# A change to a kernel

A Trainium2 kernel in Tile. Each change is traced through the code before it is run; then its result is given, and at the end why.

## The inputs

From the reference program:

~~~python
kernel_name = 'mk_cond_resid_d4_seqx_r2_8cd747'
~~~

The reference program's inputs, by name, type and shape:

~~~text
x: float32 [8, 512, 512]
cond_1024: float32 [8, 512]
mask_Bx1x1xS_ff0: float32 [8, 1, 1, 512]
L0_cond_w_W: float32 [1024, 1024]
L0_cond_w_b: float32 [1024]
L0_cond_wx_W: float32 [512, 512]
L0_cond_wx_b: float32 [512]
L0_cond_wh_W: float32 [512, 512]
L0_cond_wh_b: float32 [512]
L1_cond_Wx: float32 [512, 512]
L1_cond_Wh: float32 [512, 512]
L1_cond_b: float32 [512]
L2_cond_Wx: float32 [512, 512]
L2_cond_Wh: float32 [512, 512]
L2_cond_b: float32 [512]
L3_cond_c_attn_w: float32 [512, 1536]
L3_cond_c_attn_b: float32 [1536]
L3_cond_c_proj_w: float32 [512, 512]
L3_cond_c_proj_b: float32 [512]
L3_cond_uk_w: float32 [512, 512]
L3_cond_uk_b: float32 [512]
L3_cond_uv_w: float32 [512, 512]
L3_cond_uv_b: float32 [512]
~~~

## The kernel

This version passes the check below. Parts that the changes do not touch are left out, as marked.

~~~python
import math
from contextlib import ExitStack
import concourse.bass as bass
import concourse.tile as tile
from concourse import mybir
from concourse.masks import make_identity
from concourse._compat import with_exitstack
F32 = mybir.dt.float32
BF16 = mybir.dt.bfloat16
AF = mybir.ActivationFunctionType
ALU = mybir.AluOpType
AX = mybir.AxisListType
PSUM = bass.MemoryType.PSUM
P = 128
D = 512
KC = D // P
BP = 32
G = 4
OFF = (0, 2 * G + 1, 5 * G + 1)
AHEAD = G + 1
NS = 5
# ... lines 22 to 27 stand in the diff
def cond_residual_kernel(
    ctx: ExitStack,
    tc: tile.TileContext,
    x_blocks: bass.AP,
    cond: bass.AP,
    cond_t: bass.AP,
    mask: bass.AP,
    mask_t: bass.AP,
    w_w: bass.AP,
    w_b: bass.AP,
# ... lines 38 to 56 left out
):
    nc = tc.nc
    NB, _, _, B, TB = x_blocks.shape
    T = NB * TB
    NQ = T // P
    assert B * TB == P
    const = ctx.enter_context(tc.tile_pool(name="const", bufs=1))
    big = ctx.enter_context(tc.tile_pool(name="big", bufs=1))
    ident = const.tile([P, P], F32, name="ident")
    make_identity(nc, ident)
    ct = const.tile([P, KC, B], F32, name="ct")
    for j in range(KC):
# ... lines 69 to 75 stand in the diff
        wpool = rec.enter_context(tc.tile_pool(name="wrec", bufs=1))
# ... lines 77 to 90 stand in the diff
        def split(parts, w, r, sub):
            nc.scalar.copy(parts[:, 0, :], upper(w))
            sub.tensor_tensor(r, w, parts[:, 0, :], ALU.subtract)
            nc.scalar.copy(parts[:, 1, :], upper(r))
# ... lines 95 to 100 stand in the diff
            for j in range(KC):
                nc.sync.dma_start(
                    x[j * BP : (j + 1) * BP],
                    x_blocks[n].rearrange("(c a) j b t -> j a c b t", c=KC)[j],
                )
            xb[n] = xpool.tile([P, KC, TB, B], F32, tag="xb", name=f"xb{n}")
            nc.scalar.copy(xb[n].rearrange("p c t b -> p c b t"), x)
        load_x(0)
        for c in range(KC):
# ... lines 110 to 116 stand in the diff
            split(v0[:, c], w[:, 0 : 2 * D], r[:, 0 : 2 * D], nc.vector)
            split(v0o[:, c], w[:, 2 * D :], r[:, 2 * D :], nc.vector)
        load_x(1)
# ... lines 120 to 126 stand in the diff
        bias12 = wpool.tile([P, 2, KC], F32, name="bias12")
        bh = wpool.tile([P, KC], F32, name="bh")
        def load_bias(to, ap):
            for j in range(KC):
                nc.scalar.dma_start(
                    to[j * BP : (j + 1) * BP, :],
                    ap[j * P : (j + 1) * P].rearrange("(c a) -> a c", c=KC),
                )
        load_bias(bias0[:, 0:KC], w_b[0:D])
        load_bias(bias0[:, KC : 2 * KC], w_b[D:])
        load_bias(bias0[:, 2 * KC :], wx_b)
        load_bias(bh, wh_b)
        for l, ap in enumerate((b1, b2)):
            for u in range(2):
                q = 2 * l + u
                for v in range(2):
                    j = 2 * v + u
                    nc.scalar.dma_start(
                        bias12[q * BP : (q + 1) * BP, v, :],
                        ap[j * P : (j + 1) * P].rearrange("(c a) -> a c", c=KC),
                    )
        s0, s12 = [], []
        for i in range(2):
            s0.append(wpool.tile([P, 3 * KC, B, NS], F32, name=f"s0_{i}"))
            s12.append(wpool.tile([P, 2 * KC, B, NS], F32, name=f"s12_{i}"))
# ... lines 152 to 162 stand in the diff
            h12.append(wpool.tile([P, 2, KC, B, 4], F32, name=f"h12_{i}"))
            nc.vector.memset(h0[i], 0.0)
            nc.vector.memset(h12[i], 0.0)
        def part(h, i):
            return h[..., i]
        def top(h, i):
            return h.bitcast(BF16)[..., 2 * i + 1]
# ... lines 170 to 181 stand in the diff
            for l in range(2):
                nc.vector.tensor_copy(part(h12[i][:, l], 0), ct)
            for l in range(2):
                rest(nc.vector, h12[i][:, l])
        pg, raw = {}, {}
        def chunk_of(l, s):
            at = s - OFF[l] + AHEAD
            return at - at % G, at % G
        def tokens(t, c):
            return xb[t // TB][:, c, t % TB : t % TB + G, :].rearrange("p t b -> p (t b)")
# ... lines 192 to 215 left out
        def given(s, first):
# ... lines 217 to 219 left out
            i, n, ps = (0, 3, slice(0, P)) if first else (1, 2, rows_of(layers))
            to = gpool.tile([P, n * KC, G * B], F32, tag=f"raw{i}", name=f"raw{i}_{s}")
            raw[i, s] = to
            nc.vector.transpose(to[ps].rearrange("p c r -> p (c r)"), pg[i][ps])
        def place(s, layers):
# ... lines 225 to 227 left out
            if layers[0] == 0:
# ... lines 229 to 231 left out
                ):
                    bias = bias0[:, k].unsqueeze(2).to_broadcast([P, k.stop - k.start, B])
                    nc.gpsimd.tensor_tensor(to, share[:, k], bias, ALU.add)
            else:
                ps = rows_of(layers)
                bias = bias12[ps].rearrange("p v c -> p (v c)").unsqueeze(2)
# ... lines 238 to 252 left out
        def stream12(out, h, layers):
            for c in range(KC):
                for i in range(3):
                    for l in layers:
                        w = v12[:, l - 1, c, i].rearrange("p (v u n) -> p u v n", v=2, u=2)
                        for u in range(2):
                            q = 2 * (l - 1) + u
                            nc.tensor.matmul(
                                out[q * BP : (q + 1) * BP, :].rearrange("r (v n) -> r v n", v=2),
# ... lines 262 to 265 left out
        def turned(to, p):
            nc.vector.transpose(
                to[:, :, :, 0 : NS - 1], p.rearrange("p (k b i) -> p k b i", b=B, i=NS - 1)
            )
        def summed(to, parts):
# ... lines 271 to 276 stand in the diff
            later = [l for l in now if l]
            old0, new0 = h0[s % 2], h0[(s + 1) % 2]
            old12, new12 = h12[s % 2], h12[(s + 1) % 2]
            if 0 in now:
                ph = pst.tile([P, 2 * P], F32, tag="ph", name=f"ph_{s}")
                po = pst.tile([P, P], F32, tag="po", name=f"po_{s}")
                stream(ph, old0, v0, 2)
                stream(po, old0, v0o, 1)
            if 0 in given_to:
                give0(s)
            give12(s, [l for l in given_to if l])
# ... lines 288 to 293 stand in the diff
                    return sp.tile([P, n, B], F32, tag=name, name=f"{name}_{s}")
                def scan(to, q, ab):
                    to, q, ab = (x.rearrange("p c b i -> p (c b i)") for x in (to, q, ab))
# ... lines 297 to 318 stand in the diff
                place(s + 1, [l for l in nxt if l])
# ... lines 320 to 325 stand in the diff
                s_ = sp.tile([P, 2 * KC, B], F32, tag="s_", name=f"s_{s}")
                summed(s_[ps], s12[s % 2][ps])
                for l in later:
                    fr = rows_of([l])
                    for v in range(2):
                        nc.scalar.activation(
                            part(new12[v * 2 * BP : (v + 1) * 2 * BP, l - 1], 0),
                            s_[fr, v * KC : (v + 1) * KC],
                            AF.Tanh,
                        )
                rest(nc.gpsimd, new12 if len(later) == 2 else new12[:, later[0] - 1])
# ... lines 337 to 346 stand in the diff
            for s in range(-AHEAD, T + OFF[2]):
                n, at = divmod(s + AHEAD + 2 * G, TB)
# ... lines 349 to 468 stand in the diff
        nc.gpsimd.tensor_scalar(parts, upper(mb), nth[:, 0:1], None, ALU.mult)
        nc.gpsimd.tensor_tensor(r2, r1, upper(r1), ALU.subtract)
        nc.gpsimd.tensor_scalar(r1, upper(r1), nth[:, 1:2], None, ALU.mult)
# ... lines 472 to 479 stand in the diff
        nc.vector.memset(wt, 0.0)
        to = tails[b % 2]
        for m in range(NQ - 1):
            n = (m + 1) * P
            top = a2.tile([P, 2], F32, tag="top", name=f"top_{b}_{m}")
# ... lines 485 to 492 stand in the diff
            nc.gpsimd.tensor_copy(
                to[:, m + 1 :, (m + 1) * HG : (m + 2) * HG],
                ec[:, m + 1 :].unsqueeze(2).to_broadcast([P, NQ - 1 - m, HG]),
            )
        mk[b] = parts, masked, ntail, wt
    def values(b):
        p = wtile(f"pl_{b}")
# ... lines 500 to 506 stand in the diff
            return ap.rearrange("p (c i a) -> p c i a", c=KC, i=HG)
# ... lines 508 to 542 stand in the diff
                out.rearrange("(j c a) b t -> j c a b t", j=KC, c=KC)[j, c, :, b, :],
                res[j * BP : (j + 1) * BP, :],
            )
    def open_scores(g):
        b, c = divmod(g, KC)
# ... lines 548 to 554 stand in the diff
        p = p[:, 0 : NQ * HG].rearrange("p (m i) -> p m i", m=NQ)
        nc.vector.tensor_copy(simg, p)
        nleast = a2.tile([P, NQ, HG], F32, tag="nleast", name=f"nleast_{g}")
        ntail = mk[b][2].unsqueeze(2).to_broadcast([P, NQ, HG])
        nc.vector.scalar_tensor_tensor(nleast, simg, -1.0, ntail, ALU.mult, ALU.min)
        ntop = a2.tile([P, NQ, HG], F32, tag="ntop", name=f"ntop_{g}")
        den = a2.tile([P, NQ, HG], F32, tag="den", name=f"den_{g}")
        st[g] = simg, nleast, ntop, den
    def scores(g, m):
        b, c = divmod(g, KC)
        parts, masked = mk[b][0:2]
        _, nleast, ntop, den = st[g]
        n, qs = (m + 1) * P, slice(m * P, (m + 1) * P)
        pairs = []
        for h in range(0, HG, 2):
# ... lines 570 to 576 stand in the diff
            pairs.append((h, s))
        for h, s in pairs:
            nc.vector.copy_predicated(
                s[:, :, m * P : n], unseen.unsqueeze(1).to_broadcast([P, 2, P]),
                masked[:, qs].unsqueeze(1).to_broadcast([P, 2, P]),
            )
            top = a3.tile([P, 2], F32, tag="rtop", name=f"rtop_{g}_{m}_{h}")
            nc.vector.tensor_reduce(top, s[:, :, 0:n], AX.X, ALU.max)
            nc.vector.scalar_tensor_tensor(
                ntop[:, m, h : h + 2], top, -1.0, nleast[:, m, h : h + 2], ALU.mult, ALU.min
# ... lines 587 to 593 stand in the diff
        b = g // KC
        simg, _, ntop, den = st[g]
        two = a2.tile([P, 2, NQ, HG], F32, tag="two", name=f"two_{g}")
        nc.gpsimd.tensor_tensor(two[:, 0], simg, ntop, ALU.add)
        ntail = mk[b][2].unsqueeze(2).to_broadcast([P, NQ, HG])
        nc.gpsimd.tensor_tensor(two[:, 1], ntop, ntail, ALU.subtract)
        st["two", g] = two
    def shares_exp(g):
        two = st["two", g]
        nc.scalar.activation(two, two, AF.Exp)
        den, wt = st[g][3], mk[g // KC][3].unsqueeze(2).to_broadcast([P, NQ, HG])
        more = a2.tile([P, NQ, HG], F32, tag="more", name=f"more_{g}")
        nc.gpsimd.tensor_tensor(more, two[:, 1], wt, ALU.mult)
        nc.gpsimd.tensor_tensor(den, den, two[:, 0], ALU.add)
        nc.gpsimd.tensor_tensor(den, den, more, ALU.add)
    def divide(g):
        den, two = st[g][3], st["two", g]
# ... lines 611 to 621 stand in the diff
                x[:, m, (m + 1) * HG : (m + 2) * HG], two[:, 1, m], den[:, m], ALU.mult
# ... lines 623 to 633 stand in the diff
            for i in range(HG):
# ... lines 635 to 715 stand in the diff
    ("Wx1", "L1_cond_Wx"), ("Wh1", "L1_cond_Wh"), ("b1", "L1_cond_b"),
    ("Wx2", "L2_cond_Wx"), ("Wh2", "L2_cond_Wh"), ("b2", "L2_cond_b"),
    ("attn_w", "L3_cond_c_attn_w"), ("attn_b", "L3_cond_c_attn_b"),
    ("proj_w", "L3_cond_c_proj_w"), ("proj_b", "L3_cond_c_proj_b"),
    ("uk_wT", "L3_cond_uk_w"), ("uk_b", "L3_cond_uk_b"),
    ("uv_wT", "L3_cond_uv_w"), ("uv_b", "L3_cond_uv_b"),
]
def kernel(**inputs):
# ... lines 724 to 731 left out
    B, T, _ = x.shape
    TB = P // B
# ... lines 734 to 746 left out
    for name, a in laid.items():
        a = _np.ascontiguousarray(a)
        arrays[f"in_{name}_dram"] = a
        args.append(
            nc.dram_tensor(
# ... lines 752 to 754 left out
    args.append(nc.dram_tensor("out_dram", (D, B, T), F32, kind="ExternalOutput").ap())
# ... lines 756 to 759 left out
~~~

## The check

Each version is built for the chip and then run in the instruction-level simulator with its race detector on. The run must end, and the outputs must be finite and agree with the reference within bounds. A version can fail by a data race, a semaphore race, a deadlock, NaN or inf, wrong values, a read of memory that it has not written, or a refusal by the build. The simulator fills memory that was never written with NaN and refuses most reads of bytes that still belong to an earlier tile. Tile gives a tile its slot at its first write; tiles of one tag take their slots in the order in which the code first writes them, while other ready work may be reordered; a deadlock over slots is found when the kernel is built.

## Change 1, to the kernel above

~~~diff
--- before.py
+++ after.py
@@ -22,6 +22,7 @@
 HEADS = 16
 HD = D // HEADS
 HG = P // HD
+BLOCKS = [64] * 7 + [32, 16, 16]
 MASK_OUT = -10000.0
 LOWEST = -3.0e38
 @with_exitstack
@@ -69,7 +70,104 @@
         nc.sync.dma_start(
             ct[j * BP : (j + 1) * BP], cond_t.rearrange("(c a) j b -> j a c b", c=KC)[j]
         )
-    x3 = const.tile([P, KC, B, T], F32, name="x3")
+    dram = ctx.enter_context(tc.tile_pool(name="dram", bufs=1, space=bass.MemoryType.DRAM))
+    x_out = dram.tile([KC, P, B, T], F32, name="x_out")
+    qk_out = dram.tile([2, KC, P, B, T], F32, name="qk_out")
+    v_out = dram.tile([B, T, D], F32, name="v_out")
+    qscale = 1.0 / math.sqrt(HD)
+    bcol = const.tile([P, 5, KC], F32, name="bcol")
+    mt = const.tile([P, NQ, B], F32, name="mt")
+    unseen = const.tile([P, P], mybir.dt.int32, name="unseen")
+    nth = const.tile([P, 3], F32, name="nth")
+    three = const.tile([P, P], BF16, name="three")
+    ri = const.tile([BP, HG], F32, name="ri")
+    kb = const.tile([P, KC, B, HG], F32, name="kb")
+    OFFS = [m * (m + 1) // 2 * P for m in range(NQ + 1)]
+    made = {}
+    def setup_biases():
+        for i, ap in (
+            (0, attn_b[0:D]), (1, attn_b[D : 2 * D]), (3, uk_b), (4, attn_b[2 * D : 3 * D])
+        ):
+            nc.sync.dma_start(bcol[:, i, :], ap.rearrange("(c p) -> p c", p=P))
+        for j in range(KC):
+            nc.sync.dma_start(
+                bcol[j * BP : (j + 1) * BP, 2, :],
+                proj_b[j * P : (j + 1) * P].rearrange("(c a) -> a c", c=KC),
+            )
+        nc.gpsimd.tensor_scalar(bcol[:, 0, :], bcol[:, 0, :], qscale, None, ALU.mult)
+    def setup(psum, tag):
+        room_a = big.tile([P, KC * 3 * D], F32, tag="bigA", name="room_a")
+        room_b = big.tile([P, KC * 3 * D], F32, tag="bigB", name="room_b")
+        w_proj = room_a[:, 0 : KC * D].rearrange("p (k n) -> p k n", k=KC)
+        w_uku = room_b[:, 0 : 2 * KC * D].rearrange("p (i k n) -> p i k n", i=2, k=KC)
+        more = KC * D
+        vimg = room_a[0:B, more : more + D]
+        pick = room_a[0:B, more + D : more + D + B * BP].rearrange("p (b r) -> p b r", b=B)
+        small = room_a[:, more + 2 * D : more + 3 * D]
+        buv, bv = (room_a[0:B, more + i * D : more + (i + 1) * D] for i in (3, 4))
+        for j in range(KC):
+            for i, ap in enumerate((uk_wt, uv_wt)):
+                nc.sync.dma_start(
+                    w_uku[j * BP : (j + 1) * BP, i],
+                    ap.rearrange("(j c a) n -> j a c n", j=KC, c=KC)[j],
+                )
+        nc.sync.dma_start(buv, uv_b.partition_broadcast(B))
+        nc.sync.dma_start(bv, attn_b[2 * D : 3 * D].partition_broadcast(B))
+        nc.sync.dma_start(mt, mask_t)
+        for k in range(KC):
+            for c in range(KC):
+                nc.sync.dma_start(
+                    w_proj[:, k, c * P : (c + 1) * P].rearrange("p (j a) -> p j a", j=KC),
+                    proj_w[k * P : (k + 1) * P].rearrange("p (j c a) -> p j c a", j=KC, c=KC)[
+                        :, :, c
+                    ],
+                )
+        seen = small[:, 0:P]
+        nc.gpsimd.memset(seen, 0.0)
+        nc.gpsimd.affine_select(
+            out=seen, in_=seen, pattern=[[-1, P]], compare_op=ALU.is_ge, fill=1.0, base=0,
+            channel_multiplier=1,
+        )
+        nc.vector.tensor_copy(unseen, seen)
+        nc.vector.tensor_reduce(
+            nth, ident.rearrange("p (q r) -> p r q", q=KC)[:, 0:3, :], AX.X, ALU.add
+        )
+        one = small[:, P : P + 1]
+        nc.vector.tensor_reduce(one, nth, AX.X, ALU.add)
+        nc.vector.tensor_copy(three, one.to_broadcast([P, P]))
+        quad = small[:, P + HG : P + 2 * HG]
+        nc.vector.tensor_reduce(
+            quad, ident.rearrange("p (q r) -> p q r", q=HG), AX.X, ALU.add
+        )
+        nc.vector.tensor_reduce(
+            ri, ident[0:BP, 0:BP].rearrange("p (n i) -> p i n", i=HG), AX.X, ALU.add
+        )
+        nc.vector.memset(pick, 0.0)
+        nc.vector.tensor_copy(
+            pick[:, :, 0:HG], ident[0:B, 0:B].unsqueeze(2).to_broadcast([B, B, HG])
+        )
+        for c in range(KC):
+            pk = psum.tile([P, D], F32, tag=tag, name=f"pk_{c}")
+            for k in range(KC):
+                nc.tensor.matmul(
+                    pk[:, 0:B], w_uku[:, 0, k, c * P : (c + 1) * P], ct[:, k, :],
+                    start=(k == 0), stop=(k == KC - 1),
+                )
+            kimg = small[:, P + (c + 2) * B : P + (c + 3) * B]
+            nc.vector.tensor_scalar(kimg, pk[:, 0:B], bcol[:, 3, c : c + 1], None, ALU.add)
+            nc.vector.tensor_tensor(
+                kb[:, c], kimg.unsqueeze(2).to_broadcast([P, B, HG]),
+                quad.unsqueeze(1).to_broadcast([P, B, HG]), ALU.mult,
+            )
+        pi = psum.tile([P, D], F32, tag=tag, name="pi")
+        for k in range(KC):
+            nc.tensor.matmul(
+                pi[0:B, :], ct[:, k, :], w_uku[:, 1, k, :], start=(k == 0), stop=(k == KC - 1)
+            )
+        nc.vector.tensor_tensor(vimg, pi[0:B, :], buv, ALU.add)
+        nc.vector.tensor_tensor(vimg, vimg, bv, ALU.subtract)
+        nc.vector.tensor_scalar(mt, mt, LOWEST, None, ALU.max)
+        made.update(w_proj=w_proj, vimg=vimg, pick=pick, room_b=room_b)
     def rows(ap, c):
         return ap.rearrange("(j c a) n -> j c a n", j=KC, c=KC)[:, c]
     with ExitStack() as rec:
@@ -77,14 +175,18 @@
         gpool = rec.enter_context(tc.tile_pool(name="gx", bufs=2))
         xpool = rec.enter_context(tc.tile_pool(name="xb", bufs=5))
         sp = rec.enter_context(tc.tile_pool(name="step", bufs=2))
+        stg = rec.enter_context(tc.tile_pool(name="stg", bufs=1))
+        xo = rec.enter_context(tc.tile_pool(name="xo", bufs=2))
+        ev = rec.enter_context(tc.tile_pool(name="ev", bufs=2))
         pst = rec.enter_context(tc.tile_pool(name="pst", bufs=1, space=PSUM))
+        psq = rec.enter_context(tc.tile_pool(name="psq", bufs=2, space=PSUM))
         psg = rec.enter_context(tc.tile_pool(name="psg", bufs=1, space=PSUM))
         v0 = big.tile([P, KC, 3, 2 * D], BF16, tag="bigB", name="v0")
         v0o = wpool.tile([P, KC, 3, D], BF16, name="v0o")
         v12 = wpool.tile([P, 2, KC, 3, D], BF16, name="v12")
         w0x = big.tile([P, KC, 3 * D], F32, tag="bigA", name="w0x")
         w12x = wpool.tile([P, 2, KC, D], F32, name="w12x")
-        stage = x3.rearrange("p c b t -> p (c b t)").rearrange("p (c i n) -> p c i n", c=KC, i=2)
+        w_qkv = wpool.tile([P, KC, 3 * D], F32, name="w_qkv")
         def load_rows(eng, to, ap, c):
             for j in range(KC):
                 eng.dma_start(to[j * BP : (j + 1) * BP, :], rows(ap, c)[j])
@@ -95,6 +197,13 @@
             sub.tensor_tensor(parts[:, 2, :], r, parts[:, 1, :], ALU.subtract)
         def upper(ap):
             return ap.bitcast(BF16).rearrange("p (n two) -> p n two", two=2)[:, :, 1]
+        def load_qkv():
+            setup_biases()
+            for j in range(KC):
+                nc.sync.dma_start(
+                    w_qkv[j * BP : (j + 1) * BP],
+                    attn_w.rearrange("(j c a) n -> j a c n", j=KC, c=KC)[j],
+                )
         xb = {}
         def load_x(n):
             x = xpool.tile([P, KC, B, TB], F32, tag="xin", name=f"xin{n}", bufs=2)
@@ -110,7 +219,8 @@
             load_rows(nc.sync, w0x[:, c, 0 : 2 * D], w_w[0:D, :], c)
             load_rows(nc.scalar, w0x[:, c, 2 * D :], wx_w, c)
         for c in range(KC):
-            w, r = (stage[:, c, i, 0 : 3 * D] for i in range(2))
+            stage = stg.tile([P, 2, 3 * D], F32, tag="stage", name=f"stage_{c}")
+            w, r = stage[:, 0], stage[:, 1]
             load_rows(nc.sync, w[:, 0:D], wh_w, c)
             load_rows(nc.sync, w[:, D : 2 * D], w_w[D:, 0:D], c)
             load_rows(nc.scalar, w[:, 2 * D :], w_w[D:, D:], c)
@@ -120,7 +230,8 @@
         for i, (wx, wh) in enumerate(((wx1, wh1), (wx2, wh2))):
             for c in range(KC):
                 load_rows(nc.sync, w12x[:, i, c, :], wx, c)
-                w, r = (stage[:, c, k, i * D : (i + 1) * D] for k in range(2))
+                stage = stg.tile([P, 2, 3 * D], F32, tag="stage", name=f"stage_{i}_{c}")
+                w, r = stage[:, 0, 0:D], stage[:, 1, 0:D]
                 load_rows(nc.sync, w, wh, c)
                 split(v12[:, i, c], w, r, nc.gpsimd)
         bias0 = wpool.tile([P, 3 * KC], F32, name="bias0")
@@ -152,11 +263,11 @@
             nc.vector.tensor_copy(
                 s0[i][:, 0:KC, :, NS - 1], bh.unsqueeze(2).to_broadcast([P, KC, B])
             )
-        sh, gates = [], []
+        sh = []
+        gates = wpool.tile([P, KC, B, 2], F32, name="gates")
+        nc.vector.memset(gates, 0.0)
         for i in range(2):
             sh.append(wpool.tile([P, 2 * KC, B, 2], F32, name=f"sh_{i}"))
-            gates.append(wpool.tile([P, KC, B, 2], F32, name=f"gates_{i}"))
-            nc.vector.memset(gates[i], 0.0)
         h0, h12 = [], []
         for i in range(2):
             h0.append(wpool.tile([P, KC, B, 4], F32, name=f"h0_{i}"))
@@ -170,12 +281,9 @@
         def half(h, c):
             h = h[:, c].rearrange("p b i -> p (b i)").bitcast(BF16)
             return h.rearrange("p (n two) -> p n two", two=2)[:, :, 1]
-        def rest(eng, h, pairs=None):
-            first, upper0 = part(h, 0), top(h, 0)
-            if pairs is not None:
-                first, upper0 = pairs[..., 1], pairs.bitcast(BF16)[..., 3]
-            eng.tensor_tensor(part(h, 1), first, upper0, ALU.subtract)
-            eng.tensor_tensor(part(h, 2), part(h, 1), top(h, 1), ALU.subtract)
+        def rest(eng, h):
+            for i in range(2):
+                eng.tensor_tensor(part(h, i + 1), part(h, i), top(h, i), ALU.subtract)
         for i in range(2):
             nc.vector.tensor_copy(part(h0[i], 0), ct)
             rest(nc.vector, h0[i])
@@ -271,6 +379,73 @@
             nc.vector.tensor_reduce(to, parts, AX.X, ALU.add)
         def live(s):
             return [l for l in range(3) if 0 <= s - OFF[l] < T]
+        block, pieces, evict = {}, [], []
+        def place_of(t):
+            n, t0 = next((n, sum(BLOCKS[:n])) for n in range(len(BLOCKS)) if t < sum(BLOCKS[: n + 1]))
+            if t == t0:
+                block[n] = xo.tile([P, KC, B, BLOCKS[0]], F32, tag="xo", name=f"xo_{n}")
+            return packed(n)[:, :, :, t - t0]
+        def packed(n):
+            x = block[n].rearrange("p c b t -> p (c b t)")
+            return x[:, 0 : KC * B * BLOCKS[n]].rearrange("p (c b t) -> p c b t", c=KC, b=B)
+        def product(n, name, operands, width, done):
+            ps = []
+            step = min(width, 2 * P)
+            for at in range(0, width, step):
+                for k in range(KC):
+                    def piece(at=at, k=k):
+                        if not ps:
+                            ps.append(psq.tile([P, D], F32, tag="q", name=f"pq_{name}"))
+                        lhs, rhs = operands(k)
+                        nc.tensor.matmul(
+                            ps[0][:, at : at + step], lhs, rhs[:, at : at + step],
+                            start=(at == 0 and k == 0), stop=(k == KC - 1),
+                            skip_group_check=True,
+                        )
+                        if at + step == width and k == KC - 1:
+                            evict.append(lambda: done(ps[0][:, 0:width]))
+                    pieces.append(piece)
+        def finish(n):
+            t0, size = sum(BLOCKS[:n]), BLOCKS[n]
+            x = packed(n)
+            tokens = x.rearrange("p c b t -> p c (b t)")
+            for c in range(KC):
+                nc.sync.dma_start(x_out[c, :, :, t0 : t0 + size], x[:, c])
+            for c in range(KC):
+                for i in range(2):
+                    def done(p, c=c, i=i):
+                        e = ev.tile([P, D], F32, tag="e", name=f"e_{n}_{c}_{i}")
+                        nc.scalar.activation(
+                            e[:, 0 : B * size], p, AF.Identity,
+                            bias=bcol[:, i, c : c + 1], scale=(qscale, 1.0)[i],
+                        )
+                        nc.sync.dma_start(
+                            qk_out[i, c, :, :, t0 : t0 + size],
+                            e[:, 0 : B * size].rearrange("p (b t) -> p b t", b=B),
+                        )
+                    col = i * D + c * P
+                    product(
+                        n, f"{n}_{c}_{i}",
+                        lambda k, col=col: (w_qkv[:, k, col : col + P], tokens[:, k]),
+                        B * size, done,
+                    )
+            per = P // size
+            for b in range(0, B, per):
+                def done(p, b=b):
+                    e = ev.tile([P, D], F32, tag="e", name=f"ev_{n}_{b}")
+                    nc.scalar.copy(e, p)
+                    for i in range(per):
+                        nc.sync.dma_start(
+                            v_out[b + i, t0 : t0 + size, :], e[i * size : (i + 1) * size, :]
+                        )
+                product(
+                    n, f"{n}_v{b}",
+                    lambda k, b=b: (tokens[:, k, b * size : b * size + P], w_qkv[:, k, 2 * D :]),
+                    D, done,
+                )
+        def take(count):
+            for _ in range(min(count, len(pieces))):
+                pieces.pop(0)()
         def turn(s):
             now, nxt = live(s), live(s + 1)
             given_to = [l for l in range(3) if 0 <= chunk_of(l, s)[0] < T]
@@ -288,6 +463,7 @@
             if later:
                 p12 = pst.tile([P, 2 * P], F32, tag="p12", name=f"p12_{s}")
                 stream12(p12, old12, later)
+            take((1 + s % 2) if s < T else 6)
             if 0 in now:
                 parts = s0[s % 2]
                 def small(name, n=KC):
@@ -297,22 +473,20 @@
                     nc.vector.tensor_tensor_scan(to, q, ab, 0.0, ALU.mult, ALU.add)
                 so, og = small("so"), small("og")
                 mem = sp.tile([P, KC, B, 2], F32, tag="mem", name=f"mem_{s}")
-                last = sp.tile([P, KC, B, 2], F32, tag="last", name=f"last_{s}")
-                last_h = sp.tile([P, KC, B, 2], F32, tag="last_h", name=f"last_h_{s}")
+                th, keep, drop = small("th"), small("keep"), small("drop")
                 hm = sh[s % 2]
                 turned(parts[:, 0 : 2 * KC], ph)
                 summed(hm[..., 0], parts[:, 0 : 2 * KC])
-                nc.scalar.activation(gates[0][..., 1], hm[:, KC:, :, 0], AF.Sigmoid)
+                nc.scalar.activation(gates[..., 1], hm[:, KC:, :, 0], AF.Sigmoid)
                 turned(parts[:, 2 * KC : 3 * KC], po)
                 summed(so, parts[:, 2 * KC : 3 * KC])
                 nc.scalar.activation(og, so, AF.Sigmoid)
-                scan(mem, gates[0], hm[:, 0:KC])
-                nc.scalar.activation(last[..., 0], mem[..., 1], AF.Tanh)
-                nc.gpsimd.tensor_tensor(last[..., 1], og, part(old0, 0), ALU.mult)
-                nc.vector.tensor_scalar(gates[1][..., 1], og, -1.0, 1.0, ALU.mult, ALU.add)
-                scan(last_h, gates[1], last)
-                nc.scalar.copy(part(new0, 0), last_h[..., 1])
-                rest(nc.vector, new0, last_h)
+                scan(mem, gates, hm[:, 0:KC])
+                nc.scalar.activation(th, mem[..., 1], AF.Tanh)
+                nc.gpsimd.tensor_tensor(keep, og, part(old0, 0), ALU.mult)
+                nc.vector.scalar_tensor_tensor(drop, og, 1.0, th, ALU.subtract, ALU.mult)
+                nc.vector.tensor_tensor(part(new0, 0), keep, drop, ALU.subtract)
+                rest(nc.vector, new0)
             if 0 in nxt:
                 place(s + 1, [0])
             if [l for l in nxt if l]:
@@ -320,6 +494,8 @@
             if 0 in now:
                 x = xb[s // TB][:, :, s % TB, :]
                 nc.gpsimd.tensor_tensor(x, x, part(new0, 0), ALU.add)
+            while evict:
+                evict.pop(0)()
             if later:
                 ps = rows_of(later)
                 turned(s12[s % 2][ps], p12[ps])
@@ -337,10 +513,13 @@
                 for l in later:
                     t = s - OFF[l]
                     x = xb[t // TB][:, :, t % TB, :]
-                    to = x if l == 1 else x3[:, :, :, t]
+                    to = x if l == 1 else place_of(t)
                     nc.gpsimd.tensor_tensor(to, x, part(new12[:, l - 1], 0), ALU.add)
             given(s, True)
             given(s, False)
+            n = next((n for n in range(len(BLOCKS)) if s - OFF[2] + 1 == sum(BLOCKS[: n + 1])), None)
+            if n is not None:
+                finish(n)
         with tc.manual_schedule(
             engines={nc.tensor.engine, nc.vector.engine, nc.scalar.engine, nc.gpsimd.engine}
         ):
@@ -349,120 +528,49 @@
                 if at == 0 and 1 < n < NB:
                     load_x(n)
                 turn(s)
+                if s == TB:
+                    load_qkv()
+                if s == T + 1:
+                    setup(psq, "q")
+            while pieces:
+                take(2 * KC)
+                while evict:
+                    evict.pop(0)()
     ap_ = ctx.enter_context(tc.tile_pool(name="attn", bufs=1))
     a2 = ctx.enter_context(tc.tile_pool(name="attn2", bufs=2))
     a3 = ctx.enter_context(tc.tile_pool(name="attn3", bufs=3))
     pss = ctx.enter_context(tc.tile_pool(name="pss", bufs=2, space=PSUM))
     pw = ctx.enter_context(tc.tile_pool(name="pw", bufs=3, space=PSUM))
     pav = ctx.enter_context(tc.tile_pool(name="pav", bufs=1, space=PSUM))
-    OFFS = [m * (m + 1) // 2 * P for m in range(NQ + 1)]
     GROUPS = B * KC
     def wtile(name):
         return pw.tile([P, D], F32, tag="w", name=name)
-    w_qkv = big.tile([P, KC, 3 * D], F32, tag="bigA", name="w_qkv")
-    room = big.tile([P, 3 * KC * D], F32, tag="bigB", name="room")
-    w_uku = room[:, 0 : 2 * KC * D].rearrange("p (i k n) -> p i k n", i=2, k=KC)
-    w_proj = ap_.tile([P, KC, D], F32, name="w_proj")
-    for j in range(KC):
-        quad = slice(j * BP, (j + 1) * BP)
-        nc.sync.dma_start(
-            w_qkv[quad], attn_w.rearrange("(j c a) n -> j a c n", j=KC, c=KC)[j]
-        )
-        for i, ap in enumerate((uk_wt, uv_wt)):
-            nc.scalar.dma_start(
-                w_uku[quad, i], ap.rearrange("(j c a) n -> j a c n", j=KC, c=KC)[j]
-            )
-    for k in range(KC):
-        for c in range(KC):
-            nc.sync.dma_start(
-                w_proj[:, k, c * P : (c + 1) * P].rearrange("p (j a) -> p j a", j=KC),
-                proj_w[k * P : (k + 1) * P].rearrange("p (j c a) -> p j c a", j=KC, c=KC)[:, :, c],
-            )
-    qscale = 1.0 / math.sqrt(HD)
-    bcol = ap_.tile([P, 4, KC], F32, name="bcol")
-    for i, ap in ((0, attn_b[0:D]), (1, attn_b[D : 2 * D]), (3, uk_b)):
-        nc.sync.dma_start(bcol[:, i, :], ap.rearrange("(c p) -> p c", p=P))
-    for j in range(KC):
-        nc.sync.dma_start(
-            bcol[j * BP : (j + 1) * BP, 2, :],
-            proj_b[j * P : (j + 1) * P].rearrange("(c a) -> a c", c=KC),
-        )
-    nc.vector.tensor_scalar(bcol[:, 0, :], bcol[:, 0, :], qscale, None, ALU.mult)
-    bv = ap_.tile([P, D], F32, name="bv")
-    nc.sync.dma_start(bv, attn_b[2 * D : 3 * D].partition_broadcast(P))
-    buv = ap_.tile([B, D], F32, tag="res", name="buv")
-    nc.sync.dma_start(buv, uv_b.partition_broadcast(B))
-    mt = ap_.tile([P, NQ, B], F32, name="mt")
-    nc.sync.dma_start(mt, mask_t)
-    nc.vector.tensor_scalar(mt, mt, LOWEST, None, ALU.max)
-    unseen = ap_.tile([P, P], mybir.dt.int32, name="unseen")
-    seen = ap_.tile([P, P], F32, tag="mb", name="seen")
-    nc.gpsimd.memset(seen, 0.0)
-    nc.gpsimd.affine_select(
-        out=seen, in_=seen, pattern=[[-1, P]], compare_op=ALU.is_ge, fill=1.0, base=0,
-        channel_multiplier=1,
-    )
-    nc.vector.tensor_copy(unseen, seen)
-    nth = ap_.tile([P, 3], F32, name="nth")
-    nc.vector.tensor_reduce(
-        nth, ident.rearrange("p (q r) -> p r q", q=KC)[:, 0:3, :], AX.X, ALU.add
-    )
-    three = ap_.tile([P, P], BF16, name="three")
-    one = a2.tile([P, 1], F32, tag="one", name="one")
-    nc.vector.tensor_reduce(one, nth, AX.X, ALU.add)
-    nc.vector.tensor_copy(three, one.to_broadcast([P, P]))
-    quad_of = ap_.tile([P, HG], F32, name="quad_of")
-    nc.vector.tensor_reduce(
-        quad_of, ident.rearrange("p (q r) -> p q r", q=HG), AX.X, ALU.add
-    )
-    ri = ap_.tile([BP, HG], F32, name="ri")
-    nc.vector.tensor_reduce(
-        ri, ident[0:BP, 0:BP].rearrange("p (n i) -> p i n", i=HG), AX.X, ALU.add
-    )
-    pick = ap_.tile([B, B, BP], F32, name="pick")
-    nc.vector.memset(pick, 0.0)
-    nc.vector.tensor_copy(
-        pick[:, :, 0:HG], ident[0:B, 0:B].unsqueeze(2).to_broadcast([B, B, HG])
-    )
-    kb = ap_.tile([P, KC, B, HG], F32, name="kb")
-    for c in range(KC):
-        pk = wtile(f"pk_{c}")
-        for k in range(KC):
-            nc.tensor.matmul(
-                pk[:, 0:B], w_uku[:, 0, k, c * P : (c + 1) * P], ct[:, k, :],
-                start=(k == 0), stop=(k == KC - 1),
-            )
-        kimg = a2.tile([P, B], F32, tag="kimg", name=f"kimg_{c}")
-        nc.vector.tensor_scalar(kimg, pk[:, 0:B], bcol[:, 3, c : c + 1], None, ALU.add)
-        nc.vector.tensor_tensor(
-            kb[:, c], kimg.unsqueeze(2).to_broadcast([P, B, HG]),
-            quad_of.unsqueeze(1).to_broadcast([P, B, HG]), ALU.mult,
-        )
-    pi = wtile("pi")
-    for k in range(KC):
-        nc.tensor.matmul(
-            pi[0:B, :], ct[:, k, :], w_uku[:, 1, k, :], start=(k == 0), stop=(k == KC - 1)
-        )
-    vimg = ap_.tile([B, D], F32, name="vimg")
-    nc.vector.tensor_tensor(vimg, pi[0:B, :], buv, ALU.add)
-    prob = [ap_.tile([P, HG, OFFS[NQ]], F32, name="prob0")]
+    w_proj, vimg, pick, room = (made[x] for x in ("w_proj", "vimg", "pick", "room_b"))
+    prob = [ap_.tile([P, HG, OFFS[NQ]], F32, name=f"prob{i}") for i in range(2)]
     prob.append(room[:, 0 : HG * OFFS[NQ]].rearrange("p (i n) -> p i n", i=HG))
     r1, r2 = (room[:, HG * OFFS[NQ] + i * T : HG * OFFS[NQ] + (i + 1) * T] for i in range(2))
     extra, tails = [], []
-    for i in range(2):
+    for i in range(3):
         extra.append(ap_.tile([P, NQ, BP], F32, name=f"extra_{i}"))
         nc.vector.memset(extra[i], 0.0)
+    for i in range(2):
         tails.append(ap_.tile([P, NQ, BP], F32, name=f"tails_{i}"))
         nc.vector.memset(tails[i], 0.0)
-    qt = [ap_.tile([P, T], F32, name=f"qt_{c}") for c in range(KC)]
-    kt = [ap_.tile([P, T], F32, name=f"kt_{c}") for c in range(KC)]
-    ot = ap_.tile([P, KC, T], F32, name="ot")
-    vt, mk, st = {}, {}, {}
+    qkt, vt, xr, ot, mk, st = {}, {}, {}, {}, {}, {}
+    def load(b):
+        qkt[b] = a2.tile([P, 2, KC, T], F32, tag="qkt", name=f"qkt_{b}")
+        for i in range(2):
+            nc.sync.dma_start(qkt[b][:, i], qk_out[i, :, :, b, :].rearrange("c p t -> p c t"))
+        vt[b] = a2.tile([P, NQ, D], F32, tag="vt", name=f"vt_{b}")
+        nc.sync.dma_start(vt[b], v_out[b].rearrange("(m p) n -> p m n", p=P))
+    def load_tokens(b):
+        xr[b] = a2.tile([P, KC, T], F32, tag="xr", name=f"xr_{b}")
+        nc.sync.dma_start(xr[b], x_out[:, :, b, :].rearrange("c p t -> p c t"))
     def masks(b):
-        mb = ap_.tile([P, T], F32, tag="mb", name=f"mb_{b}")
+        mb = a2.tile([P, T], F32, tag="mb", name=f"mb_{b}")
         nc.sync.dma_start(mb, mask[b].partition_broadcast(P))
         nc.gpsimd.tensor_scalar(mb, mb, LOWEST, None, ALU.max)
-        parts = ap_.tile([P, T], BF16, tag="parts", name=f"parts_{b}")
+        parts = a2.tile([P, T], BF16, tag="parts", name=f"parts_{b}")
         def upper(t):
             return t.bitcast(BF16).rearrange("p (n two) -> p n two", two=2)[:, :, 1]
         nc.gpsimd.tensor_tensor(r1, mb, upper(mb), ALU.subtract)
@@ -472,8 +580,11 @@
         nc.gpsimd.tensor_tensor(parts, parts, r1, ALU.add)
         nc.gpsimd.tensor_scalar(r2, r2, nth[:, 2:3], None, ALU.mult)
         nc.gpsimd.tensor_tensor(parts, parts, r2, ALU.add)
-        masked = ap_.tile([P, T], F32, tag="masked", name=f"masked_{b}")
+        masked = a2.tile([P, T], F32, tag="masked", name=f"masked_{b}")
         nc.gpsimd.tensor_scalar(masked, mb, MASK_OUT, None, ALU.add)
+        mk[b] = parts, masked, mb
+    def beyond(b):
+        parts, masked, mb = mk[b]
         ntail = a2.tile([P, NQ], F32, tag="ntail", name=f"ntail_{b}")
         nc.vector.memset(ntail, -LOWEST)
         wt = a2.tile([P, NQ], F32, tag="wt", name=f"wt_{b}")
@@ -485,8 +596,9 @@
             nc.vector.tensor_reduce(top[:, 0:1], mb[:, n:], AX.X, ALU.max)
             nc.vector.tensor_scalar(top[:, 1:2], top[:, 0:1], -1.0, None, ALU.mult)
             nc.vector.tensor_scalar(ntail[:, m : m + 1], top[:, 1:2], MASK_OUT, None, ALU.subtract)
+            rest = ap_.tile([P, T], F32, tag="rest", name=f"rest_{b}_{m}")
             nc.scalar.activation(
-                r1[:, n:], mb[:, n:], AF.Exp, bias=top[:, 1:2], accum_out=wt[:, m : m + 1]
+                rest[:, n:], mb[:, n:], AF.Exp, bias=top[:, 1:2], accum_out=wt[:, m : m + 1]
             )
             ec = a2.tile([P, NQ], F32, tag="ec", name=f"ec_{b}_{m}")
             nc.scalar.activation(ec[:, m + 1 :], mt[:, m + 1 :, b], AF.Exp, bias=top[:, 1:2])
@@ -500,7 +612,7 @@
         nc.tensor.matmul(p[0:BP, :], pick[:, b, :], vimg, start=True, stop=False)
         for l in range(1, NQ):
             nc.tensor.matmul(
-                p[0:BP, :], tails[b % 2][:, l, :], vt[b, l], start=False, stop=(l == NQ - 1)
+                p[0:BP, :], tails[b % 2][:, l, :], vt[b][:, l], start=False, stop=(l == NQ - 1)
             )
         v = ap_.tile([BP, D], F32, tag="vl", name=f"vl_{b}")
         def by_head(ap):
@@ -508,35 +620,16 @@
         own = ri.unsqueeze(1).unsqueeze(3).to_broadcast([BP, KC, HG, HD])
         nc.vector.tensor_tensor(by_head(v), by_head(p[0:BP, :]), own, ALU.mult)
         st["v", b] = v
-    def make_qk(b, c, i):
-        p = wtile(f"p{'qk'[i]}_{b}_{c}")
-        col = i * D + c * P
-        for k in range(KC):
-            nc.tensor.matmul(
-                p, w_qkv[:, k, col : col + P], x3[:, k, b, :], start=(k == 0), stop=(k == KC - 1)
-            )
-        nc.scalar.activation(
-            (qt, kt)[i][c], p, AF.Identity, bias=bcol[:, i, c : c + 1], scale=(qscale, 1.0)[i]
-        )
-    def make_v(b, m):
-        p = wtile(f"pv_{b}_{m}")
-        for k in range(KC):
-            nc.tensor.matmul(
-                p, x3[:, k, b, m * P : (m + 1) * P], w_qkv[:, k, 2 * D :],
-                start=(k == 0), stop=(k == KC - 1),
-            )
-        vt[b, m] = a2.tile([P, D], F32, tag=f"vt{m}", name=f"vt_{b}_{m}")
-        nc.vector.tensor_tensor(vt[b, m], p, bv, ALU.add)
     def make_out(b, c):
         p = wtile(f"po_{b}_{c}")
         for k in range(KC):
             nc.tensor.matmul(
-                p, w_proj[:, k, c * P : (c + 1) * P], ot[:, k, :],
+                p, w_proj[:, k, c * P : (c + 1) * P], ot[b][:, k, :],
                 start=(k == 0), stop=(k == KC - 1),
             )
-        res = ap_.tile([P, T], F32, tag="res", name=f"res_{b}_{c}")
+        res = a2.tile([P, T], F32, tag="res", name=f"res_{b}_{c}")
         nc.vector.scalar_tensor_tensor(
-            res, p, bcol[:, 2, c : c + 1], x3[:, c, b, :], ALU.add, ALU.add
+            res, p, bcol[:, 2, c : c + 1], xr[b][:, c, :], ALU.add, ALU.add
         )
         for j in range(KC):
             nc.sync.dma_start(
@@ -548,7 +641,7 @@
         p = wtile(f"pim_{g}")
         for m in range(NQ):
             nc.tensor.matmul(
-                p[:, m * HG : (m + 1) * HG], qt[c][:, m * P : (m + 1) * P], kb[:, c, b, :],
+                p[:, m * HG : (m + 1) * HG], qkt[b][:, 0, c, m * P : (m + 1) * P], kb[:, c, b, :],
                 start=(m == 0), stop=(m == NQ - 1), skip_group_check=True,
             )
         simg = a2.tile([P, NQ, HG], F32, tag="simg", name=f"simg_{g}")
@@ -570,7 +663,9 @@
             s = pss.tile([P, 2, D], F32, tag="s", name=f"s_{g}_{m}_{h}")
             for i in range(2):
                 hs = slice((h + i) * HD, (h + i + 1) * HD)
-                nc.tensor.matmul(s[:, i, 0:n], qt[c][hs, qs], kt[c][hs, 0:n], start=True, stop=False)
+                nc.tensor.matmul(
+                    s[:, i, 0:n], qkt[b][hs, 0, c, qs], qkt[b][hs, 1, c, 0:n], start=True, stop=False
+                )
             for i in range(2):
                 hs = slice((h + i) * HD, (h + i + 1) * HD)
                 nc.tensor.matmul(s[:, i, 0:n], three[hs, :], parts[hs, 0:n], start=False, stop=True)
@@ -587,7 +682,7 @@
             )
             for i in range(h, h + 2):
                 nc.scalar.activation(
-                    prob[g % 2][:, i, OFFS[m] : OFFS[m + 1]], s[:, i - h, 0:n], AF.Exp,
+                    prob[g % 3][:, i, OFFS[m] : OFFS[m + 1]], s[:, i - h, 0:n], AF.Exp,
                     bias=ntop[:, m, i : i + 1], accum_out=den[:, m, i : i + 1],
                 )
     def shares(g):
@@ -611,11 +706,11 @@
         nc.vector.reciprocal(den, den)
         for m in range(NQ):
             n = (m + 1) * P
-            p = prob[g % 2][:, :, OFFS[m] : OFFS[m + 1]]
+            p = prob[g % 3][:, :, OFFS[m] : OFFS[m + 1]]
             nc.gpsimd.tensor_tensor(
                 p, p, den[:, m, :].unsqueeze(2).to_broadcast([P, HG, n]), ALU.mult
             )
-        x = extra[g % 2]
+        x = extra[g % 3]
         nc.gpsimd.tensor_tensor(x[:, :, 0:HG], two[:, 0], den, ALU.mult)
         for m in range(NQ - 1):
             nc.gpsimd.tensor_tensor(
@@ -623,11 +718,6 @@
             )
     def sums(g, between):
         b, c = divmod(g, KC)
-        px = wtile(f"px_{g}")
-        for m in range(NQ):
-            nc.tensor.transpose(px[0:BP, m * P : (m + 1) * P], extra[g % 2][:, m, :], ident)
-        xt = ap_.tile([BP, T], F32, tag="xt", name=f"xt_{g}")
-        nc.scalar.copy(xt, px[0:BP, :])
         av = pav.tile([P, T], F32, tag="av", name=f"av_{g}")
         blocks = [(m, l) for m in range(NQ) for l in range(m + 1)]
         def add_values(m, l, pt):
@@ -635,81 +725,86 @@
                 ch = c * P + i * HD
                 nc.tensor.matmul(
                     av[i * HD : (i + 1) * HD, m * P : (m + 1) * P],
-                    vt[b, l][:, ch : ch + HD], pt[:, i, :],
+                    vt[b][:, l, ch : ch + HD], pt[:, i, :],
                     start=(m == 0), stop=False, skip_group_check=True,
                 )
-        last = None
+        px = wtile(f"px_{g}")
+        for m in range(NQ):
+            nc.tensor.transpose(px[0:BP, m * P : (m + 1) * P], extra[g % 3][:, m, :], ident)
+        xt = ap_.tile([BP, T], F32, tag="xt", name=f"xt_{g}")
+        nc.scalar.copy(xt, px[0:BP, :])
+        late = []
         for k, (m, l) in enumerate(blocks):
             tr = pw.tile([P, HG, P], F32, tag="w", name=f"tr_{g}_{k}")
-            at = OFFS[m] + l * P
+            off = OFFS[m] + l * P
             for i in range(HG):
-                nc.tensor.transpose(tr[:, i, :], prob[g % 2][:, i, at : at + P], ident)
-            pt = a2.tile([P, HG, P], F32, tag="pt", name=f"pt_{g}_{k}")
-            if k % 2:
+                nc.tensor.transpose(tr[:, i, :], prob[g % 3][:, i, off : off + P], ident)
+            pt = a3.tile([P, HG, P], F32, tag="pt", name=f"pt_{g}_{k}")
+            if k in (1, 3, 5, 8):
+                nc.scalar.copy(pt, tr)
+            else:
                 nc.vector.tensor_copy(pt, tr)
-            else:
-                nc.scalar.copy(pt, tr)
-            if last:
-                add_values(*last)
-            last = m, l, pt
+            late.append((m, l, pt))
             between(k)
-        add_values(*last)
+            if k >= 2:
+                add_values(*late.pop(0))
+        while late:
+            add_values(*late.pop(0))
         nc.tensor.matmul(
             av, st["v", b][:, c * P : (c + 1) * P], xt, start=False, stop=True,
             skip_group_check=True,
         )
-        nc.scalar.copy(ot[:, c, :], av)
-    def fill(b, c):
         if c == 0:
-            return [lambda k=k: make_out(b - 1, k) for k in range(KC)] if b else []
-        if b + 1 == B:
-            return []
-        n = b + 1
-        return {
-            1: [lambda: make_qk(n, 0, 0), lambda: make_qk(n, 0, 1), lambda: make_v(n, 0),
-                lambda: make_v(n, 1)],
-            2: [lambda: make_qk(n, 1, 0), lambda: make_qk(n, 1, 1), lambda: make_v(n, 2),
-                lambda: make_v(n, 3)],
-            3: [lambda: make_qk(n, 2, 0), lambda: make_qk(n, 2, 1), lambda: make_qk(n, 3, 0),
-                lambda: make_qk(n, 3, 1)],
-        }[c]
+            ot[b] = a2.tile([P, KC, T], F32, tag="ot", name=f"ot_{b}")
+        nc.scalar.activation(ot[b][:, c, :], av, AF.Identity, bias=bcol[:, 4, c : c + 1])
+    def run(g):
+        b, c = divmod(g, KC)
+        ahead = g + 2 if g + 2 < GROUPS else None
+        if ahead is not None:
+            open_scores(ahead)
+        def between(k):
+            if ahead is not None and k in (0, 2, 4, 6):
+                scores(ahead, NQ - 1 - k // 2)
+            if g + 1 < GROUPS:
+                if k == 0:
+                    shares(g + 1)
+                if k == 1:
+                    shares_exp(g + 1)
+                if k == 2:
+                    divide(g + 1)
+            if k == 8 and g >= 0 and b:
+                make_out(b - 1, c)
+            if g >= 0 and b + 1 < B:
+                if c == 0 and k == 1:
+                    load(b + 1)
+                if c == 0 and k == 3:
+                    masks(b + 1)
+                if c == 1 and k == 1:
+                    beyond(b + 1)
+                if c == 3 and k == 9:
+                    values(b + 1)
+            if c == 1 and k == 1 and g >= 0:
+                load_tokens(b)
+        if g >= 0:
+            sums(g, between)
+        else:
+            for k in range(10):
+                between(k)
     with tc.manual_schedule(
         engines={nc.tensor.engine, nc.vector.engine, nc.scalar.engine, nc.gpsimd.engine}
     ):
+        load(0)
         masks(0)
+        beyond(0)
+        open_scores(0)
+        for m in reversed(range(NQ)):
+            scores(0, m)
+        run(-1)
+        values(0)
+        for g in range(GROUPS):
+            run(g)
         for c in range(KC):
-            make_qk(0, c, 0)
-            make_qk(0, c, 1)
-            make_v(0, c)
-        for g in range(-1, GROUPS):
-            b, c = divmod(g, KC)
-            more = fill(b, c) if g >= 0 else []
-            if g >= 0 and c == 0:
-                values(b)
-            nxt = g + 1 < GROUPS
-            if nxt:
-                open_scores(g + 1)
-            for i, m in enumerate(reversed(range(NQ))):
-                if nxt:
-                    scores(g + 1, m)
-                if i < len(more):
-                    more[i]()
-            if nxt:
-                shares(g + 1)
-            if c == 2 and b + 1 < B:
-                masks(b + 1)
-            def between(k, nxt=nxt, g=g):
-                if nxt and k == 2:
-                    shares_exp(g + 1)
-                if nxt and k == 4:
-                    divide(g + 1)
-            if g >= 0:
-                sums(g, between)
-            else:
-                between(2)
-                between(4)
-        for k in range(KC):
-            make_out(B - 1, k)
+            make_out(B - 1, c)
 _NAMES = [
     ("w_W", "L0_cond_w_W"), ("w_b", "L0_cond_w_b"), ("wx_W", "L0_cond_wx_W"),
     ("wx_b", "L0_cond_wx_b"), ("wh_W", "L0_cond_wh_W"), ("wh_b", "L0_cond_wh_b"),
~~~

### Trace

1. Hunks in order.
   - Constants: `BLOCKS` is added.
   - Setup: `x3` goes; DRAM tiles `x_out`, `qk_out`, `v_out`, small const tiles, `setup_biases` and `setup` (rooms under tags bigA, bigB) arrive.
   - Pools: `stg` (1), `xo` (2), `ev` (2) and PSUM `psq` (2); `w_qkv` moves into `wpool`; staging moves to tag "stage".
   - `gates` becomes one tile; `rest` loses `pairs`.
   - `place_of`, `packed`, `product`, `finish`, `take` are new: they project finished token blocks during the recurrence.
   - `turn`: `take(...)`, the layer-0 formula, `while evict`, `place_of(t)`, `finish(n)`.
   - Main loop: `load_qkv` at s = TB, `setup` at s = T + 1, a final drain.
   - Attention: reloads from DRAM, three `prob`/`extra` buffers, `pt` in three, bias moved to `bcol[:, 4]`, new order in `run`.

2. Sizes. `turned` splits `ph` (256 columns) into 8 * B * 4, so B = 8 and TB = 16. `make_out` combines a [P, D] PSUM tile with `res` [P, T], so T = 512, NQ = 4, NB = 32. `OFF` = (0, 9, 21), AHEAD = 5. `BLOCKS` sums to 448 + 32 + 16 + 16 = 512, with starts 0, 64, ..., 384, 448, 480, 496.

3. Layer-0 formula. `drop` = (og - 1) * th; `keep - drop` = og * old + (1 - og) * th, which is what the old two-element scan gave. `rest` writes part 1 from part 0 and part 2 from part 1. `gates[..., 0]` stays 0 from the memset and the sigmoid writes index 1. The values hold.

4. Staging. Each `stage` tile has `w` filled by DMA and `r` written by `sub.tensor_tensor(r, w, ...)` before `upper(r)` reads it. One slot serialises the trips and Tile orders the reuse. Closed.

5. Accumulation in `product`. `start=(at == 0 and k == 0)` clears the bank's bits once. Columns 256:512 then meet clear bits at k = 0, overwrite, and accumulate at k = 1..3. The Trainium skill's PSUM page describes exactly this: first flag only on the first matmul in the bank, with later groups on disjoint columns. M is 128 in both kinds (`tokens[:, k, b * size : b * size + P]`; for size 16, 8 * 16 = 128). Closed.

6. Banks in the recurrence: ph, po, p12 are 3, `psq` 2, and `psg` holds pg[0] and pg[1] as far as the printed lines show, 7 of 8. Attention: 4 + 3 + 1 = 8.

7. SBUF in attention, bytes per partition: const about 2,200; big 49,152; prob 40,960; extra and tails 2,560; rest, vl, xt 6,144; qkt 32,768; vt 16,384; xr 16,384; mb, parts, masked 10,240; res 4,096; ot 16,384; pt 6,144; small about 1,300. That is about 204,700 against roughly 212,992 usable. It fits.

8. Piece counts. For size 64, q/k products number 8, width 512, two column steps of four k: 64 pieces. V products number 4 (b = 0, 2, 4, 6) with 8 pieces: 32. Total 96 per block. `take((1 + s % 2) if s < T else 6)` runs 1.5 pieces per turn on average, 96 per 64 turns. The rate just matches blocks of 64.

9. First trips of the `xo` ring. `finish(n)` fires when s - 20 equals the block's end. Block 0: end 64, s = 84; its pieces run in turns 85..148. Block 1 is first written at t = 64, s = 85. Block 2 is first written at t = 128, s = 149. `xo` has two slots, and block 0's last matmul is written in turn 148, ahead of the write in 149. Does the ring hold? For blocks of 64, yes, with no slack.

10. Middle trip: block 5 ends at 384, finishes at s = 404, and its 96 pieces run in turns 405..468. Block 6 ends at 448 and finishes at s = 468. Block 7 is first written at t = 448, s = 469, into block 5's slot. Closed.

11. Last trips, where blocks shrink. Block 8 is first written at t = 480, s = 501, by `nc.gpsimd.tensor_tensor(to, x, part(new12[:, l - 1], 0), ALU.add)` with `to = place_of(t)`. Block 7 (finished at s = 500) holds one slot with all 48 of its pieces still queued. Block 6 holds the other. Pieces taken in turns 469..501: 17 odd turns at 2 and 16 even at 1, so 50 of block 6's 96. Forty-six matmuls that read `tokens` of `xo_6` have not been written into the PE stream. Neither slot can be free.

12. When would `xo_6` be freed? Turns 469..511 take 65; turns 512 to 516 take 6 each, and 65 + 30 = 95, so its last matmul is in turn 517. Its slot is released only after that matmul.

13. Can the rest proceed while that write waits? `manual_schedule` names tensor, vector, scalar and gpsimd, so these engines keep the written order. The write of turn 501 stands on gpsimd ahead of turn 502's `keep` product and `rest(nc.gpsimd, new12 ...)`. `new0` of turn 502 needs `keep`; turn 503's `stream(ph, old0, v0, 2)` on PE needs that `new0`. PE therefore stops at turn 503, before the matmuls of turns 503..517 that would free `xo_6`. The chain is gpsimd write of `xo_8` -> release of `xo_6` -> PE matmul in turn 517 -> PE stream in turn 503 -> `new0` of turn 502 -> gpsimd `keep` of turn 502 -> the write of `xo_8`. It is a cycle.

14. Could an escape exist in the order of calls? `take` comes once per turn at a fixed count, and the `while pieces` drain comes after the whole loop. Nothing drains the queue before s = 501. All `xo` tiles share tag "xo" and one shape, so a small block cannot use a spare part of another slot. No escape in the printed lines.

15. `setup` at s = 513. 77 pieces have been taken since block 6 finished: 64 q/k, one V product, and 5 of 8 of the next, so one "q" tile is open. `pk_0` takes the other slot, freed by the earlier eviction, and `pk_1` can follow once `kimg` has read `pk_0`, if slots come from the free pool. Rooms: w0x is last used by s = 506 and v0 at s = 511. Offsets in `room_a` (vimg 2048, pick 2560..2816, small 3072, buv 3584, bv 4096..4608) do not overlap.

16. Value bias. `vimg` has bv subtracted and `ot` adds `bcol[:, 4]` after normalisation; weights sum to 1 because `den` includes both `two` terms. Correct. The three-deep `prob[g % 3]` maps index 2 to `room`, beside r1 and r2 at 5120 and 5632; separate columns.

17. Weighing. Arithmetic and space hold. The slot wait at s = 501 rests on counts alone (50 < 96, two slots, three live blocks) and is met on every schedule that keeps the written engine order. The expected failure is a deadlock over the slots of tag "xo", found at build. The remaining doubt is whether the manual section really pins PE against gpsimd as its arguments say.

Verdict before the run: it deadlocks (chance of passing: 5 in 100).

### Result

The version deadlocked.

~~~text
DeadlockException: Deadlock detected!
Tile room_b_98438 (needed by I-98439, InstDMACopy from kernel.py::110) is waiting for a slot of tag 'bigB' of pool 'big' (bufs=1); all of that tag's slots are held by v0_113.
Tile room_a_98437 (needed by I-98447, InstDMACopy from kernel.py::114) is waiting for a slot of tag 'bigA' of pool 'big' (bufs=1); all of that tag's slots are held by w0x_116.
Tile xo_8_96383 (needed by I-96384, InstTensorTensor from kernel.py::517) is waiting for a slot of tag 'xo' of pool 'xo' (bufs=2); all of that tag's slots are held by xo_6_77830, xo_7_90203.
If the tiles on a line above must be live at the same time, raise bufs= for their tag or give some of them another tag.
  line 851, in kernel: with _tile.TileContext(nc) as tc:
~~~

## Trying a fix

Steps 11 to 13 found this fault: xo_8 waits for a slot of tag 'xo' (bufs=2) while xo_6 and xo_7 hold both. The lines for room_b_98438 and room_a_98437 follow from it, since v0 and w0x are still needed by the stalled turns. A third slot supplies what three live blocks need.

~~~diff
--- before.py
+++ after.py
@@ -177,5 +177,5 @@
         sp = rec.enter_context(tc.tile_pool(name="step", bufs=2))
         stg = rec.enter_context(tc.tile_pool(name="stg", bufs=1))
-        xo = rec.enter_context(tc.tile_pool(name="xo", bufs=2))
+        xo = rec.enter_context(tc.tile_pool(name="xo", bufs=3))
         ev = rec.enter_context(tc.tile_pool(name="ev", bufs=2))
         pst = rec.enter_context(tc.tile_pool(name="pst", bufs=1, space=PSUM))
~~~

xo_8 takes the third slot at turn 501. xo_9 is first written in turn 517 and needs the slot of xo_6, whose 96th piece is the first one taken in that same turn, ahead of the write, so no cycle remains. The slot costs 8,192 bytes per partition; the printed recurrence tiles come to about 195,000, so about 203,000 of about 212,800. Left-out tiles or a hidden fault in the untested attention part are the remaining risk. Chance of passing: 77 in 100.

The patched version passed the check.

The run confirms that the third slot clears the slot wait, that both rooms get their slots and that the outputs agree; the patched version was not run on a chip. The patch cures the fault for the check and keeps the projections inside the recurrence. It gives up 8,192 bytes per partition there, by the tile's shape; the run prints no space total. Issuing more pieces per turn from turn 469 would be another place to mend.

## Why change 1 failed

The rule is that a slot is free only after its tile's last reader, so a write that waits for the slot must not stand ahead of work which that reader needs. It comes from Tile's slot handling, with the written engine order of `manual_schedule`. Before the change `x3` held every token in columns of its own, and its projections were written after the recurrence, so no write waited for them.

On a chip. The build stops while the instructions are being ordered, so no program exists and nothing reaches a chip.

The trace in hindsight. Steps 11 to 13 decided it, and their counts hold when recounted.

The result answers the doubt left in step 17 in favour of the trace: it agrees with a manual section that holds gpsimd and PE to written order, though the message does not print the chain itself. Step 6 rested on an unseen use of `psg` for its bank count, and the verdict did not need it. Step 15's checks of the rooms and the "q" slots were not tested by the first build, which stopped with both rooms still waiting. The patched version built and ran to the end with those lines unchanged.

To carry over. When deferred work reads rotating buffers in an in-order schedule, count the pieces issued before each buffer's reuse against those queued, above all where block sizes shrink at the end. With no spare buffer, a rate that just matches full blocks does not cover a short block that follows a full one.
